# A change to a kernel

A Trainium2 kernel in raw Bass. Each change is traced through the code before it is run; then its result is given, and at the end why.

## The inputs

From the reference program:

~~~python
kernel_name = 'mk_pixart_resid_d4_seqx_r8_b17e47'
~~~

The reference program's inputs, by name, type and shape:

~~~text
x: float32 [8, 256, 128]
ctx_1024: float32 [8, 1601, 128]
condB_tau: float32 [8]
fside_BxS2_0: float32 [8, 1601]
condB_pt: float32 [8]
_lenS2: int32 [8]
L0_xcond_Wq: float32 [128, 128]
L0_xcond_bq: float32 [128]
L0_xcond_Wk: float32 [128, 128]
L0_xcond_bk: float32 [128]
L0_xcond_Wv: float32 [128, 128]
L0_xcond_bv: float32 [128]
L0_xcond_Wo: float32 [128, 128]
L0_xcond_bo: float32 [128]
L0_ffn_w1: float32 [512, 128]
L0_ffn_w2: float32 [128, 512]
L1_xcond_Wq: float32 [128, 128]
L1_xcond_bq: float32 [128]
L1_xcond_Wk: float32 [128, 128]
L1_xcond_bk: float32 [128]
L1_xcond_Wv: float32 [128, 128]
L1_xcond_bv: float32 [128]
L1_xcond_Wo: float32 [128, 128]
L1_xcond_bo: float32 [128]
L1_ffn_gate_w: float32 [8, 128]
L1_ffn_w1: float32 [8, 512, 128]
L1_ffn_w2: float32 [8, 128, 512]
L1_ffn_w3: float32 [8, 512, 128]
L2_xcond_W_a: float32 [128, 128]
L2_xcond_W_c: float32 [128, 256]
L2_ffn_gate_w: float32 [8, 128]
L2_ffn_gate_up_proj: float32 [8, 128, 256]
L2_ffn_down_proj: float32 [8, 128, 128]
L3_xcond_Wq: float32 [128, 128]
L3_xcond_bq: float32 [128]
L3_xcond_Wk: float32 [128, 128]
L3_xcond_bk: float32 [128]
L3_xcond_Wv: float32 [128, 128]
L3_xcond_bv: float32 [128]
L3_xcond_Wo: float32 [128, 128]
L3_xcond_bo: float32 [128]
L3_ffn_norm_scale: float32 [128]
L3_ffn_w_router: float32 [8, 128]
L3_ffn_w_up: float32 [8, 512, 128]
L3_ffn_w_down: float32 [8, 128, 256]
~~~

## The kernel

This version passes the check below. Parts that the changes do not touch are left out, as marked.

~~~python
from contextlib import ExitStack
import concourse.bass as bass
from concourse import mybir
from concourse.alu_op_type import AluOpType as ALU
F32 = mybir.dt.float32
F32R = mybir.dt.float32r
BF16 = mybir.dt.bfloat16
U32 = mybir.dt.uint32
I32 = mybir.dt.int32
ACT = mybir.ActivationFunctionType
AX = mybir.AxisListType
B, S, D = 8, 256, 128
L = 1601
H, DK = 16, 8
P = 128
TILES = B * S // P
TOK = B * S
QT = S // P
KC = -(-L // P)
LAST = L - (KC - 1) * P
G, J = 4, 4
ROWS = J * DK
E = 8
LN_EPS, RMS_EPS, L2_EPS, Q_EPS = 1e-5, 1e-6, 1e-9, 1e-5
ROUND = 1.5 * 2.0 ** 23
# ... lines 26 to 36 stand in the diff
    _at = GUARD_START + _k * UNITS // GUARD_TILES
    GUARD_AT.setdefault(_at % UNITS, []).append((1 if _at >= 0 else 2, _k))
assert GUARD_START + (GUARD_TILES - 1) * UNITS // GUARD_TILES < MAX_AT
EARLY = [k for tiles in GUARD_AT.values() for ahead, k in tiles if ahead == 2]
def guard_tiles(unit, g, last):
# ... lines 42 to 49 stand in the diff
    out, n = [], 0
    for g in range(G):
        here = {}
        for unit, item in SIDE[g]:
            if first and g == 0 and item in ("T", "AT", "WO"):
                continue
            if last and (item[0] in "KV" or (item == "Q" and g >= 2) or (item == "R" and g == 3)):
                continue
            here[unit] = (item, n)
            n += 1
        out.append(here)
    return out, n
# ... lines 62 to 74 stand in the diff
    top = ExitStack()
    def sb(name, shape, dt=F32, ctx=top):
        return ctx.enter_context(nc.sbuf_tensor(name, shape, dt))
    def psum(name, shape, ctx):
        return ctx.enter_context(nc.psum_tensor(name, shape, F32))
    def sem(name, ctx=top):
        return ctx.enter_context(nc.semaphore(name))
    with top:
        m = {
            "x": sb("x_sb", [P, TOK]),
            "xnT": sb("xnT", [P, TOK]),
            "ident": sb("ident", [P, P]),
            "qmask": sb("qmask", [P, J]),
            "shiftmask": sb("shiftmask", [P, J]),
            "restmask": sb("restmask", [P, J]),
            "tau": sb("tau_all", [P, B]),
            "nm": sb("nm", [P, QT, 32]),
        }
        split = nc.dram_tensor("delta_split", (2, B, L), F32, kind="Internal").ap()
        setup(nc, t, m, split, sem, sb)
        for layer in (0, 1):
            norm(nc, t, m, f"L{layer}a", False)
            attention(nc, t, m, split, layer)
            if layer == 0:
                quantised_ffn(nc, t, m)
            else:
# ... lines 101 to 111 left out
def setup(nc, t, m, split, sem, sb):
    with ExitStack() as ctx:
# ... lines 114 to 133 left out
        def _(dve):
# ... lines 135 to 138 left out
            nc.vector.memset(m["nm"][:, :, :], 0.0).then_inc(stepped, 1)
            dve.wait_ge(stepped, 3)
            nc.vector.memset(m["nm"][:, :, J:J + 2], 1.0).then_inc(stepped, 1)
# ... lines 142 to 155 left out
def norm(nc, t, m, tag, rms, xn=None):
    with ExitStack() as ctx:
        def sb(name, shape, dt=F32):
            return ctx.enter_context(nc.sbuf_tensor(f"{tag}_{name}", shape, dt))
# ... lines 160 to 185 left out
        def _(dve):
# ... lines 187 to 192 left out
            done(nc.vector.tensor_reduce(total, x3, axis=AX.X, op=ALU.add))
# ... lines 194 to 196 left out
            done(nc.vector.tensor_reduce(total, square3, axis=AX.X, op=ALU.add))
# ... lines 198 to 201 left out
            if rms:
                dve.wait_ge(squared, 2)
                done(nc.vector.tensor_reduce(total, square3, axis=AX.X, op=ALU.add))
# ... lines 205 to 237 left out
                last.then_inc(turned, 1)
def attention(nc, t, m, split, layer):
    tag = f"L{layer}"
    with ExitStack() as ctx:
        def sb(name, shape, dt=F32):
            return ctx.enter_context(nc.sbuf_tensor(f"{tag}_{name}", shape, dt))
        sems = []
        def sem(name):
            sems.append(ctx.enter_context(nc.semaphore(f"{tag}_{name}")))
            return sems[-1]
        def psum(name, shape):
            return ctx.enter_context(nc.psum_tensor(f"{tag}_{name}", shape, F32))
        ident = m["ident"]
        wq = sb("wq", [P, G, 3, ROWS])
        wk, wv, wo = sb("wk", [P, D]), sb("wv", [P, D]), sb("wo", [P, D])
        bq = sb("bq", [3 * ROWS, G])
        taubq = sb("taubq", [3 * ROWS, G, B])
        bk = sb("bk", [P, 1])
        bv, bo = sb("bv", [P, D]), sb("bo", [P, D])
        ctxT = sb("ctxT", [P, L])
        kfull = sb("kfull", [P, L])
        khigh, klow = sb("khigh", [P, L], F32R), sb("klow", [P, L], F32R)
        kst = [sb(f"kst{g}", [P, L], F32R) for g in range(G)]
        qst = [sb(f"qst{g}", [P, J, S], F32R) for g in range(G)]
        tq = [sb(f"tq{i}", [3 * ROWS, S]) for i in range(2)]
        tqh = sb("tqh", [3 * ROWS, S], F32R)
# ... lines 264 to 278 stand in the diff
        ctx_in = sem("ctx_in")
        kst_in = [sem(f"kst_in{g}") for g in range(G)]
        side_ready, side_taken = sem("side_ready"), sem("side_taken")
        guard_scored, guard_reduced = sem("guard_scored"), sem("guard_reduced")
        scores_ready, exp_done, pv_done = sem("scores_ready"), sem("exp_done"), sem("pv_done")
        o_taken = sem("o_taken")
        max_ready, shift_ready = sem("max_ready"), sem("shift_ready")
        kfull_ready, khigh_ready, klow_ready = sem("kfull_ready"), sem("khigh_ready"), sem("klow_ready")
        tq_ready, tq_high, tq_split = sem("tq_ready"), sem("tq_high"), sem("tq_split")
        qst_ready = sem("qst_ready")
        rcp_ready, att_done, attb_ready, attT_ready = sem("rcp_ready"), sem("att_done"), sem("attb_ready"), sem("attT_ready")
        wo_taken, x_added = sem("wo_taken"), sem("x_added")
        vx_ready, vx_cleared, spread_turn, split_turn = (
            sem("vx_ready"), sem("vx_cleared"), sem("spread_turn"), sem("split_turn"))
        taubq_ready, kst_cleared = sem("taubq_ready"), sem("kst_cleared")
        ctx.callback(clear, nc, sems)
        block = ctx.enter_context(nc.Block())
        LOADS = 3 * G + 3 + 1 + 1 + 2
        def step(b, g):
            return b * G + g
        def keys(c):
            return slice(c * P, c * P + chunk_rows(c))
        @block.sync
        def _(sp):
            for g in range(G):
                for r in range(3):
                    sp.dma_start(wq[:, g, r, :], t[f"{tag}_WqT"][:, g * ROWS:(g + 1) * ROWS]).then_inc(w_in, 16)
            for name, where in (("Wk", wk), ("Wv", wv), ("Wo", wo)):
                sp.dma_start(where[:, :], t[f"{tag}_{name}T"]).then_inc(w_in, 16)
# ... lines 308 to 313 left out
            def fill_stack(b, g):
                rows = slice(g * ROWS, (g + 1) * ROWS)
                for r, part in enumerate((khigh, klow, khigh)):
                    sp.dma_start(kst[g][r * ROWS:(r + 1) * ROWS, :].bitcast(F32), part[rows, :].bitcast(F32)).then_inc(kst_in[g], 16)
                sp.dma_start(kst[g][100:102, :].bitcast(F32), split[:, bass.ds(b, 1), :].rearrange("a o l -> (a o) l")).then_inc(kst_in[g], 16)
            load_context(0)
            sp.wait_ge(klow_ready, 1)
            sp.wait_ge(kst_cleared, G)
            for g in range(G):
                fill_stack(0, g)
            def batch(b, first, last):
                if not first:
                    sp.wait_ge(scores_ready, step(b, 0) * UNITS)
# ... lines 327 to 329 left out
                sp.wait_ge(side_ready, 8 if first else side_base(b, first, last) - AFTER_V3)
                load_context(b + 1)
                sp.wait_ge(klow_ready, b + 2)
                sp.wait_ge(scores_ready, step(b, 1) * UNITS)
                fill_stack(b + 1, 0)
                for g in (1, 2):
                    sp.wait_ge(scores_ready, step(b, g + 1) * UNITS)
# ... lines 337 to 343 left out
        def _(pe):
            def wait_side(n):
                pe.wait_ge(side_taken, n)
            def item(name, b, g, n):
                if not (name == "K0" and isinstance(n, int) and n == 0):
# ... lines 349 to 352 left out
                        pe.wait_ge(ctx_in, 16 * b + 32)
                    width = min(512, L - 512 * c)
                    last = nc.tensor.matmul(side[:, 0:width], wk[:, :], ctxT[:, 512 * c:512 * c + width], start=True, stop=True)
                elif name[0] == "V":
                    v = int(name[1])
                    for i, c in enumerate(range(4 * v, min(4 * v + 4, KC))):
                        last = nc.tensor.matmul(side[0:chunk_rows(c), i * P:(i + 1) * P], ctxT[:, keys(c)], wv[:, :], start=True, stop=True)
                elif name == "Q":
                    g2, b2 = (g + 2) % G, b + (g + 2) // G
                    last = nc.tensor.matmul(side[0:3 * ROWS, 0:S], wq[:, g2, :, :].rearrange("p r c -> p (r c)"),
                                            m["xnT"][:, bass.ds(b2 * S, S)], start=True, stop=True)
                elif name == "R":
                    pe.wait_ge(max_ready, step(b, g) + 2)
                    for q in range(QT):
                        last = nc.tensor.matmul(side[96:128, q * P:(q + 1) * P], nm[:, q, :], ident[:, :], start=True, stop=True)
                elif name == "T":
                    pe.wait_ge(o_taken, step(b, g))
                    for q in range(QT):
                        last = nc.tensor.transpose(side[:, q * P:(q + 1) * P], osb[:, q * P:(q + 1) * P], ident[:, :])
                elif name == "AT":
                    pe.wait_ge(attb_ready, b)
                    for q in range(QT):
                        last = nc.tensor.transpose(side[:, q * P:(q + 1) * P], attb[:, q, :], ident[:, :])
                elif name == "WO":
                    pe.wait_ge(attT_ready, b)
                    for q in range(QT):
# ... lines 379 to 393 stand in the diff
                for j in range(J):
                    last = nc.tensor.matmul(o_ps[32 * j:32 * j + 32, 0:S], vx[0:n, g * J + j, c, :],
                                            probs[(2 * g + 2 * c + j // 2) % 4][0:n, j % 2 * S:(j % 2 + 1) * S],
                                            start=c == 0, stop=c == KC - 1)
                last.then_inc(pv_done, 2)
            pe.wait_ge(w_in, LOADS * 16)
            for n, name in enumerate(["K0", "K1", "K2", "K3", "V0", "V1", "V2", "V3"]):
                item(name, -1, 1, n)
            for n, s in ((8, 0), (9, 1)):
                item("Q", 0, s - 2, n)
            pe.wait_ge(kst_in[0], 64)
            pe.wait_ge(qst_ready, 2)
            for k in range(GUARD_TILES):
                guard(0, 0, k)
            item("R", 0, -1, 10)
            pe.wait_ge(kst_in[1], 64)
            pe.wait_ge(qst_ready, 4)
            for k in sorted(EARLY):
                guard(1, 1, k)
            def batch(b, first, last):
                items, _ = side_items(first, last)
                base = side_base(b, first, last)
                for g in range(G):
                    s = step(b, g)
                    for u in range(UNITS):
                        if u in items[g]:
                            name, n = items[g][u]
                            item(name, b, g, base + n)
                        for ahead, k in guard_tiles(u, g, last):
                            g1, b1 = (g + ahead) % G, b + (g + ahead) // G
                            if k == 0:
                                pe.wait_ge(kst_in[g1], 64 * b1 + 64)
                                pe.wait_ge(qst_ready, 2 * (s + ahead) + 2)
# ... lines 427 to 436 stand in the diff
                            if u == LAG:
                                pe.wait_ge(vx_ready, s + 1)
                                if not (first and g == 0):
                                    pe.wait_ge(o_taken, s)
                            values(s, g, (u - LAG) // 2)
                        elif u == 1 and not (first and g == 0):
                            values(s - 1, (g - 1) % G, KC - 1)
            batch(0, True, False)
            with pe.Fori(1, B - 1) as b:
                batch(b, False, False)
            batch(B - 1, False, True)
            values(B * G - 1, G - 1, KC - 1)
            n = SIDE_START + N_FIRST + N_MID * (B - 2) + N_LAST
            for i, name in enumerate(("T", "AT", "WO")):
                item(name, B, 0, n + i)
        @block.scalar
        def _(act):
            def item(name, b, g, n):
                if name[0] in "KVQ" or name == "AT":
                    act.wait_ge(side_ready, n + 1)
                if name[0] == "K":
                    c = int(name[1])
                    width = min(512, L - 512 * c)
                    if c == 0 and not (isinstance(b, int) and b == -1):
                        act.wait_ge(klow_ready, b + 1)
                    nc.scalar.activation(kfull[:, 512 * c:512 * c + width], side[:, 0:width], ACT.Identity,
# ... lines 463 to 465 left out
                elif name[0] == "V":
                    v = int(name[1])
                    if v == 0:
                        act.wait_ge(vx_cleared, 2) if isinstance(b, int) and b == -1 else act.wait_ge(vx_ready, b * G + G)
# ... lines 470 to 474 left out
                elif name == "Q":
                    g2, b2 = (g + 2) % G, b + (g + 2) // G
                    s2 = step(b, g) + 2
                    if not (isinstance(s2, int) and s2 < 2):
# ... lines 479 to 483 left out
                    nc.scalar.sem_inc(side_taken, 1)
                elif name == "AT":
                    if not (isinstance(b, int) and b == 1):
                        act.wait_ge(wo_taken, b - 1)
                    nc.scalar.activation(attT[:, :], side[:, 0:S], ACT.Copy).then_inc(attT_ready, 1)
                    act.wait_ge(attT_ready, b)
                    nc.scalar.sem_inc(side_taken, 1)
            def take_output(s):
                act.wait_ge(pv_done, s * UNITS + UNITS)
                if not (isinstance(s, int) and s == 0):
                    act.wait_ge(att_done, s)
                nc.scalar.activation(osb[:, :], o_ps[:, 0:S], ACT.Copy).then_inc(o_taken, 1)
            act.wait_ge(w_in, LOADS * 16)
            act.wait_ge(taubq_ready, 1)
            for n, name in enumerate(["K0", "K1", "K2", "K3", "V0", "V1", "V2", "V3"]):
                item(name, -1, 1, n)
            for n, s in ((8, 0), (9, 1)):
                item("Q", 0, s - 2, n)
            def batch(b, first, last):
                items, _ = side_items(first, last)
                base = side_base(b, first, last)
                for g in range(G):
                    s = step(b, g)
                    for u in range(UNITS):
                        c = u // 2
                        act.wait_ge(scores_ready, s * UNITS + u + 1)
# ... lines 510 to 516 stand in the diff
                        if u in items[g]:
                            name, n = items[g][u]
                            item(name, b, g, base + n)
            batch(0, True, False)
            with act.Fori(1, B - 1) as b:
                batch(b, False, False)
            batch(B - 1, False, True)
            take_output(B * G - 1)
            item("AT", B, 0, SIDE_START + N_FIRST + N_MID * (B - 2) + N_LAST + 1)
        @block.vector
        def _(dve):
            def item(name, b, g, n):
                if name == "R":
                    g1 = (g + 1) % G
                    dve.wait_ge(side_ready, n + 1)
                    nc.vector.tensor_tensor(qst[g1][96:128, :, :], side[96:128, None, 0:S].to_broadcast([32, J, S]),
                                            m["shiftmask"][96:128, :, None].to_broadcast([32, J, S]), ALU.mult)\
                        .then_inc(shift_ready, 1)
                    dve.wait_ge(shift_ready, step(b, g) + 2)
                    nc.vector.sem_inc(side_taken, 1)
                elif name == "T":
                    g0 = (g - 1) % G
                    s0 = step(b, g) - 1
                    dve.wait_ge(side_ready, n + 1)
                    turned = side[:, 0:S].rearrange("p (q j r) -> p q j r", q=QT, r=32)
                    nc.vector.reciprocal(rcp[:, :, :], turned[:, :, :, DK]).then_inc(rcp_ready, 1)
                    dve.wait_ge(rcp_ready, s0 + 1)
                    if g0 == 0 and not (isinstance(b, int) and b == 0):
                        dve.wait_ge(attb_ready, b)
                    for q in range(QT):
                        last = nc.vector.tensor_tensor(att[:, q, g0 * ROWS:(g0 + 1) * ROWS].rearrange("p (j e) -> p j e", e=DK),
                                                       turned[:, q, :, 0:DK], rcp[:, q, :, None].to_broadcast([P, J, DK]), ALU.mult)
                    last.then_inc(att_done, 1)
                    dve.wait_ge(att_done, s0 + 1)
                    nc.vector.sem_inc(side_taken, 1)
                    if g0 == G - 1:
                        nc.vector.tensor_tensor(attb[:, :, :], att[:, :, :], bv[:, None, :].to_broadcast([P, QT, D]), ALU.add)\
                            .then_inc(attb_ready, 1)
                elif name == "WO":
                    dve.wait_ge(side_ready, n + 1)
                    nc.vector.tensor_tensor(wotmp[:, :].rearrange("p (q d) -> p q d", q=QT), side[:, 0:S].rearrange("p (q d) -> p q d", q=QT),
                                            bo[:, None, :].to_broadcast([P, QT, D]), ALU.add).then_inc(wo_taken, 1)
                    dve.wait_ge(wo_taken, b)
                    nc.vector.sem_inc(side_taken, 1)
# ... lines 561 to 576 stand in the diff
            last.then_inc(taubq_ready, 1)
# ... lines 578 to 588 stand in the diff
                for g in range(G):
# ... lines 590 to 596 stand in the diff
                            name, n = items[g][u]
                            item(name, b, g, base + n)
            batch(0, True, False)
            with dve.Fori(1, B - 1) as b:
                batch(b, False, False)
            batch(B - 1, False, True)
            n = SIDE_START + N_FIRST + N_MID * (B - 2) + N_LAST
            item("T", B, 0, n)
            item("WO", B, 0, n + 2)
        @block.gpsimd
        def _(pool):
            def spread(b, g, stacks):
                pool.wait_ge(qst_ready, 2 * stacks)
                if not (isinstance(b, int) and b == 0 and g == 0):
                    pool.wait_ge(vx_ready, step(b, g))
                nc.gpsimd.sem_inc(spread_turn, 1)
                nc.gpsimd.tensor_copy(vx[:, g * J:(g + 1) * J, :, 0:DK],
                                      vc[:, :, g * ROWS:(g + 1) * ROWS].rearrange("p c (j e) -> p j c e", e=DK)).then_inc(vx_ready, 1)
            def stack(b, g):
                g2, s2 = (g + 2) % G, step(b, g) + 2
                x, low = tq[g2 % 2], slice(2 * ROWS, 3 * ROWS)
                pool.wait_ge(tq_ready, s2 + 1)
                if not (isinstance(s2, int) and s2 < G):
                    pool.wait_ge(scores_ready, (s2 - 3) * UNITS)
                if not (isinstance(s2, int) and s2 == 0):
                    pool.wait_ge(qst_ready, 2 * s2)
                if g >= 0:
                    pool.wait_ge(vx_ready, G * b + G)
# ... lines 625 to 630 left out
                nc.gpsimd.tensor_tensor(qst[g2][96:128, :, :], m["ident"][96:128, None, 0:1].to_broadcast([32, J, S]),
                                        m["restmask"][96:128, 1:2, None].to_broadcast([32, J, S]), ALU.add).then_inc(qst_ready, 1)
                pool.wait_ge(qst_ready, 2 * s2 + 1)
                nc.gpsimd.tensor_tensor(qst[g2][0:3 * ROWS, :, :], tq[g2 % 2][:, None, :].to_broadcast([3 * ROWS, J, S]),
                                        m["qmask"][0:3 * ROWS, :, None].to_broadcast([3 * ROWS, J, S]), ALU.mult).then_inc(qst_ready, 1)
            def split_keys(b, stacks):
                pool.wait_ge(kfull_ready, 4 * b + 8)
                if not (isinstance(b, int) and b == -1):
# ... lines 639 to 654 left out
            for g in range(G):
                spread(0, g, 2)
            def batch(b, first, last):
                items, _ = side_items(first, last)
                base = side_base(b, first, last)
                for g in range(G):
                    if g == 0 and not first:
                        pool.wait_ge(pv_done, step(b, 0) * UNITS)
                        spread(b, 3, G * b + 2)
                    if not (last and g >= 2):
                        stack(b, g)
                    if g == 1 and not last:
                        split_keys(b, G * b + 4)
                    if g == 3 and not last:
                        n = [n for here in items for name, n in here.values() if name == "V3"][0]
                        pool.wait_ge(side_taken, base + n + 1)
                        for i in range(3):
                            pool.wait_ge(pv_done, step(b, i + 1) * UNITS)
                            spread(b + 1, i, G * b + 6)
# ... lines 674 to 677 left out
def quantised_ffn(nc, t, m):
# ... lines 679 to 681 left out
    with outer:
# ... lines 683 to 685 left out
        def sb(name, shape, dt=F32):
            return ctx.enter_context(nc.sbuf_tensor(f"q_{name}", shape, dt))
# ... lines 688 to 691 left out
        def psum(name, shape, dt=F32):
            return ctx.enter_context(nc.psum_tensor(f"q_{name}", shape, dt))
# ... lines 694 to 707 left out
        xT_ps = psum("xT_ps", [P, TOK], BF16)
        h_ps = [psum(f"h_ps{i}", [P, HID]) for i in range(2)]
        t_ps = [psum(f"t_ps{i}", [P, 1024], BF16) for i in range(2)]
        y_ps = [psum(f"y_ps{i}", [P, 512]) for i in range(2)]
# ... lines 712 to 751 left out
        def _(dve):
# ... lines 753 to 761 left out
            done(nc.vector.tensor_reduce(amax[:, :], sc3, axis=AX.X, op=ALU.max))
# ... lines 763 to 781 left out
            def pair(b, first):
                for i in range(2):
# ... lines 784 to 786 left out
                    nc.vector.tensor_reduce(q[:, 0:1], h[i][:, :], axis=AX.X, op=ALU.max, apply_absolute_value=True).then_inc(hstep, 1)
# ... lines 788 to 820 left out
        def _(pe):
# ... lines 822 to 827 left out
            pe.wait_ge(stepped, FINAL_STEP)
            pe.wait_ge(xqT_ready, 1)
            def pair(b, first):
                for i in range(2):
                    n = 2 * b + i
                    if not first:
                        pe.wait_ge(gelu_done, n - 1)
                    nc.tensor.matmul(h_ps[i][:, :], xqT[:, bass.ds(n * P, P)], wq[:, 0, :], start=True, stop=True).then_inc(h_ready, 1)
                for i in range(2):
                    n = 2 * b + i
                    pe.wait_ge(hq_ready, n + 1)
                    if not first:
                        pe.wait_ge(hqT_ready, n - 1)
                    for c in range(HC):
                        last = nc.tensor.transpose(t_ps[i][:, c * P:(c + 1) * P], hq[i][:, c * P:(c + 1) * P], identb[:, :])
                    last.then_inc(turned, 1)
                for i in range(2):
                    n = 2 * b + i
                    pe.wait_ge(hqT_ready, n + 1)
                    if not first:
                        pe.wait_ge(x_added, n - 1)
                    for c in range(HC):
                        last = nc.tensor.matmul(y_ps[i][:, 0:D], hqT[i][:, c * P:(c + 1) * P], wq[:, 1, c * P:(c + 1) * P],
                                                start=c == 0, stop=c == HC - 1)
                    last.then_inc(y_ready, 1)
            pair(0, True)
# ... lines 854 to 862 stand in the diff
    with ExitStack() as ctx:
        def sb(name, shape, dt=F32):
            return ctx.enter_context(nc.sbuf_tensor(f"{tag}_{name}", shape, dt))
        sems = []
        def sem(name):
            sems.append(ctx.enter_context(nc.semaphore(f"{tag}_{name}")))
            return sems[-1]
        gate = sb("gate", [P, E])
        number = sb("number", [P, E])
        score, share, other = (sb(n, [P, TILES, E]) for n in ("score", "share", "other"))
        pair = sb("pair", [P, TILES, 2 * E], F32R)
        best, where = sb("best", [P, TILES, 8]), sb("where", [P, TILES, 8], U32)
        wheref = sb("wheref", [P, TILES, 2])
        small = sb("small", [P, 6, TILES])
        a, b_, c_, w1, w2, d_ = (small[:, i, :] for i in range(6))
        s_ps = ctx.enter_context(nc.psum_tensor(f"{tag}_s_ps", [P, TILES * E], F32))
        t_ps = [ctx.enter_context(nc.psum_tensor(f"{tag}_t_ps{i}", [P, 512], F32)) for i in range(4)]
        loaded, scored, stepped, raised, turned, x_high_ready, x_low_ready, w_high_ready, w_low_ready = (
            sem(n) for n in ("loaded", "scored", "stepped", "raised", "turned", "x_high_ready", "x_low_ready", "w_high_ready", "w_low_ready"))
        w_in = [sem(f"w_in{i}") for i in range(stages)]
        softmax_first = layer == 2
        ctx.callback(clear, nc, sems)
        block = ctx.enter_context(nc.Block())
        @block.sync
        def _(sp):
            sp.dma_start(gate[:, :], t[f"L{layer}_gateT"]).then_inc(loaded, 16)
            sp.dma_start(number[:, :], t["numbers"][None, 0:E].to_broadcast([P, E])).then_inc(loaded, 16)
            load(sp, 0, early, w_in, w_low_ready)
# ... lines 891 to 894 left out
        def _(dve):
# ... lines 896 to 906 left out
            done(nc.vector.tensor_copy(score[:, :, :], s_ps[:, :].rearrange("p (n e) -> p n e", e=E)))
            if softmax_first:
                done(nc.vector.tensor_reduce(a, score[:, :, :], axis=AX.X, op=ALU.max))
                done(nc.vector.tensor_tensor(score[:, :, :], score[:, :, :], wide(a), ALU.subtract))
                dve.wait_ge(raised, 1)
                done(nc.vector.tensor_reduce(a, other[:, :, :], axis=AX.X, op=ALU.add))
                done(nc.vector.reciprocal(b_, a))
                done(nc.vector.tensor_tensor(score[:, :, :], other[:, :, :], wide(b_), ALU.mult))
            for i in range(TILES):
                last = nc.vector.max(best[:, i, :], score[:, i, :])
            done(last)
            for i in range(TILES):
                last = nc.vector.max_index(where[:, i, :], best[:, i, :], score[:, i, :])
# ... lines 920 to 941 left out
            numbers = number[:, None, :].to_broadcast([P, TILES, E])
# ... lines 943 to 954 left out
        def _(pool):
            for e in range(early):
# ... lines 957 to 960 left out
        def _(act):
            nc.scalar.activation(x_high[:, :], m["xnT"][:, :], ACT.Copy).then_inc(x_high_ready, 1)
            act.wait_ge(stepped, steps_to_raise)
            if softmax_first:
                nc.scalar.activation(other[:, :, :], score[:, :, :], ACT.Exp).then_inc(raised, 1)
            else:
                nc.scalar.activation(c_, a, ACT.Exp).then_inc(raised, 1)
            for e in range(early):
# ... lines 969 to 983 left out
def experts(nc, t, m, layer):
    shape = MIXTURES[layer]
    NC, tag = shape["chunks"], f"e{layer}"
    W = EXPERT_TOK
    GROUPS = TOK // W
    V = E * NC
# ... lines 990 to 993 left out
    assert V % BUFS == 0 and E % BUFS == 0 and V >= 8 and GROUPS >= 3
    outer = ExitStack()
    with outer:
        ctx = outer
        def sb(name, shape_, dt=F32):
            return ctx.enter_context(nc.sbuf_tensor(f"{tag}_{name}", shape_, dt))
# ... lines 1000 to 1008 left out
        def split_high(e, start, w_in, ready):
            loads = sum(i % STAGES == e % STAGES for i in range(start, e + 1))
# ... lines 1011 to 1016 left out
        early = shape["early"]
        route(nc, t, m, layer, shares, x_high, x_low, early, STAGES, load, split_high, split_low)
# ... lines 1019 to 1022 left out
        def psum(name):
            return ctx.enter_context(nc.psum_tensor(f"{tag}_{name}", [P, W], F32))
# ... lines 1025 to 1027 left out
        gated = [sb(f"gated{i}", [P, W]) for i in range(2)]
# ... lines 1029 to 1031 left out
        y_ps, t_ps = psum("y_ps"), psum("t_ps")
        share_ps, g_ps, l_ps = ([psum(f"{n}{i}") for i in range(2)] for n in ("share_ps", "g_ps", "l_ps"))
# ... lines 1034 to 1049 left out
        def _(sp):
            sp.dma_start(select[:, :, :], t["select"]).then_inc(select_in, 16)
            load(sp, early, E, w_in, w_low_ready)
            sp.wait_ge(select_in, 16)
        @block.tensor
        def _(pe):
# ... lines 1056 to 1060 left out
            def share(r, e):
                if not (isinstance(r, int) and r == 0 and e < 2):
                    pe.wait_ge(xc_ready, r * E + e - 1)
                nc.tensor.matmul(share_ps[e % 2][:, :], select_rounded[:, e % E, :], shares[:, tokens(r, e)], start=True, stop=True).then_inc(share_ready, 1)
            def product_down(v, n):
                e, c = v // NC, v % NC
                pe.wait_ge(hid_low_ready, n + 1)
                product(y_ps[:, :], weights(e, shape["down"] + c * P), (hid_high[v % BUFS][:, :], hid_low[v % BUFS][:, :]),
                        v == 0, v == V - 1).then_inc(down_done, 1)
# ... lines 1070 to 1076 left out
            def group(r, first, last):
                x = x_high[:, tokens(r, 0)], x_low[:, tokens(r, 0)]
                for v in range(V):
                    e, c, n = v // NC, v % NC, r * V + v
                    if first and c == 0 and e >= early:
                        pe.wait_ge(w_low_ready, e - early + 1)
                    if not (first and v < 2):
                        pe.wait_ge(silu_done, n - 1)
                    at = shape["gated"] + c * P
# ... lines 1086 to 1090 left out
                    at = shape["linear"] + c * P
# ... lines 1092 to 1097 left out
                    if not (first and v < 2):
                        product_down((v - 2) % V, n - 2)
                    if v == 3 and not first:
                        turn(r - 1, isinstance(r, int) and r == 1)
# ... lines 1102 to 1108 left out
            for v in (V - 2, V - 1):
                product_down(v, (GROUPS - 1) * V + v)
            turn(GROUPS - 1, False)
        @block.scalar
        def _(act):
            def input_high(r, e):
                f = r * E + e
                act.wait_ge(xc_ready, f + 1)
                if not (isinstance(r, int) and r == 0 and e < BUFS):
# ... lines 1118 to 1124 left out
            def take_y(r, first):
                act.wait_ge(down_done, (r + 1) * V)
# ... lines 1127 to 1129 left out
            def group(r, first, last):
                for v in range(V):
                    n = r * V + v
# ... lines 1133 to 1135 left out
                    nc.scalar.activation(gated[v % 2][:, :], g_ps[v % 2][:, :], ACT.Silu).then_inc(silu_done, 1)
                    if first and v % NC == 0 and early + v // NC < E:
                        split_high(early + v // NC, early, w_in, w_high_ready)
# ... lines 1139 to 1141 left out
                    if not (first and v == 0):
                        hidden_high((v - 1) % V, n - 1, not (first and v - 1 < BUFS))
                    if v == 1 and not first:
                        take_y(r - 1, isinstance(r, int) and r == 1)
# ... lines 1146 to 1152 left out
            hidden_high(V - 1, GROUPS * V - 1, True)
            take_y(GROUPS - 1, False)
        @block.gpsimd
        def _(pool):
# ... lines 1157 to 1161 left out
            def group(r, first, last):
                for e in range(E):
                    if first and early + e < E:
                        pool.wait_ge(w_high_ready, e + 1)
                        split_low(early + e, w_low_ready)
# ... lines 1167 to 1173 left out
        def _(dve):
            def scale_input(r, e):
                f = r * E + e
                dve.wait_ge(share_ready, f + 1)
                if not (isinstance(r, int) and r == 0 and e < 2):
# ... lines 1179 to 1187 left out
            def group(r, first, last):
                for v in range(V):
                    e, c, n = v // NC, v % NC, r * V + v
# ... lines 1191 to 1194 left out
                    nc.vector.tensor_tensor(hid[v % 2][:, :], gated[v % 2][:, :], l_ps[v % 2][:, :], ALU.mult).then_inc(hid_ready, 1)
                    if c == 0 and not (last and e + AHEAD >= E):
                        scale_input(r, e + AHEAD)
                    if not (first and v == 0):
                        hidden_low((v - 1) % V, n - 1)
# ... lines 1200 to 1206 left out
            hidden_low(V - 1, GROUPS * V - 1)
            add(GROUPS - 1)
def local_attention(nc, t, m):
    WINDOW, POWER, MASKED = 16.0, 128.0, 1e9
    with ExitStack() as ctx:
# ... lines 1212 to 1215 left out
        def sb(name, shape, dt=F32):
            return ctx.enter_context(nc.sbuf_tensor(f"w_{name}", shape, dt))
        def psum(name, cols):
            return ctx.enter_context(nc.psum_tensor(f"w_{name}", [P, cols], F32))
        wa, wc = sb("wa", [P, D]), sb("wc", [P, 2, D])
        number = sb("number", [P, L])
# ... lines 1222 to 1230 left out
        after, valid, below = sb("after", [P, L]), sb("valid", [P, L]), sb("below", [P, L])
        aT = sb("aT", [P, S])
        masked = [sb(f"masked{i}", [P, L]) for i in range(QT)]
        alT = sb("alT", [P, KC, S])
        stat = [sb(f"stat{i}", [P, 4]) for i in range(QT)]
        cT, hT = sb("cT", [P, S]), sb("hT", [P, S])
        s_ps = psum("s_ps", 2048)
        t_ps = [psum(f"t_ps{i}", 512) for i in range(2)]
        c_ps, o_ps = psum("c_ps", 512), psum("o_ps", 512)
# ... lines 1240 to 1251 left out
        def take_turned(copy, q, i, **more):
            chunks = range(4 * i, min(4 * i + 4, KC))
            n = len(chunks) * P
            rows = P if i < TURNS - 1 else LAST
            return copy(alT[0:rows, 4 * i:4 * i + len(chunks), q * P:(q + 1) * P],
# ... lines 1257 to 1260 left out
        def _(sp):
            sp.dma_start(wa[:, :], t["L2_xcond_W_a"]).then_inc(w_in, 16)
            sp.dma_start(wc[:, :, :], t["L2_WcT"].rearrange("(a p) o -> p a o", p=P)).then_inc(w_in, 16)
            sp.dma_start(number[:, :], t["numbers"][None, :].to_broadcast([P, L])).then_inc(w_in, 16)
# ... lines 1265 to 1286 left out
        def _(pool):
            def keys(n, first):
                pool.wait_ge(ctx_in, 16 * n + 16)
                pool.wait_ge(valid_ready, n + 1)
                if not first:
                    pool.wait_ge(scored, 2 * n)
                nc.gpsimd.tensor_tensor(ctxv[:, :], ctxT[:, :], valid[:, :], ALU.mult).then_inc(keys_ready, 1)
                pool.wait_ge(keys_ready, n + 1)
# ... lines 1295 to 1305 left out
            keys(0, True)
            values(0, True)
            with pool.Fori(1, B) as n:
                keys(n, False)
                values(n, False)
        @block.vector
        def _(dve):
# ... lines 1313 to 1328 left out
            def window(n, first):
                for i, column in enumerate((start, end)):
# ... lines 1331 to 1334 left out
                nc.vector.tensor_scalar(after[:, :], number[:, :], bounds[:, 0:1], None, ALU.is_ge).then_inc(after_ready, 1)
# ... lines 1336 to 1339 left out
                nc.vector.scalar_tensor_tensor(valid[:, :], number[:, :], bounds[:, 1:2], after[:, :], ALU.is_le, ALU.mult).then_inc(valid_ready, 1)
# ... lines 1341 to 1395 left out
            for q in range(QT):
                mask(0, q, True)
            for q in range(QT):
# ... lines 1399 to 1407 left out
        def _(act):
            act.wait_ge(stepped, FIRST_STEPS)
            nc.scalar.activation(gauss[:, :, :], gauss[:, :, :], ACT.Exp, scale=-1.0 / POWER).then_inc(gauss_ready, 1)
# ... lines 1411 to 1413 left out
            def exp(n, q):
                act.wait_ge(minus_ready, 2 * n + q + 1)
                nc.scalar.activation(masked[q][:, :], masked[q][:, :], ACT.Exp, bias=stat[q][:, 1:2],
# ... lines 1417 to 1423 left out
            def batch(b, first, last):
# ... lines 1425 to 1431 left out
                if not (isinstance(b, int) and b >= B - 2):
# ... lines 1433 to 1443 left out
        def _(pe):
# ... lines 1445 to 1460 left out
            def turn(b, q, first):
                n = 2 * b + q
                pe.wait_ge(aligned, n + 1)
                for i in range(TURNS):
                    if i >= 2 or not first:
                        pe.wait_ge(alT_ready[i % 2], 2 * n + i // 2)
                    for k, c in enumerate(range(4 * i, min(4 * i + 4, KC))):
                        rows = chunk_rows(c)
                        last = nc.tensor.transpose(t_ps[i % 2][0:rows, k * P:(k + 1) * P], masked[q][:, c * P:c * P + rows], m["ident"][:, :])
                    last.then_inc(turned, 1)
            def batch(b, first, last):
                if not last:
                    scores(b + 1, 0, False)
                for q in range(QT):
# ... lines 1475 to 1482 left out
                for c in range(KC):
                    rows = chunk_rows(c)
# ... lines 1485 to 1490 left out
                for q in range(QT):
                    final = nc.tensor.transpose(c_ps[:, q * P:(q + 1) * P], hT[:, q * P:(q + 1) * P], m["ident"][:, :])
                final.then_inc(o_turned, 1)
                if not (isinstance(b, int) and b >= B - 2):
# ... lines 1495 to 1504 left out
def kernel(**inputs):
# ... lines 1506 to 1511 left out
    for layer in (0, 1, 3):
        for w in ("Wq", "Wk", "Wv", "Wo"):
            arrays[f"L{layer}_{w}T"] = a[f"L{layer}_xcond_{w}"].T
        arrays[f"L{layer}_bq_rows"] = np.tile(a[f"L{layer}_xcond_bq"].reshape(G, ROWS).T, (3, 1))
        for v in ("bk", "bv", "bo"):
            arrays[f"L{layer}_xcond_{v}"] = a[f"L{layer}_xcond_{v}"]
    arrays["L0_w1T"], arrays["L0_w2T"] = a["L0_ffn_w1"].T, a["L0_ffn_w2"].T
    arrays["L2_WcT"] = a["L2_xcond_W_c"].T
# ... lines 1520 to 1522 left out
    arrays["L1_gateT"], arrays["L2_gateT"], arrays["L3_gateT"] = a["L1_ffn_gate_w"].T, a["L2_ffn_gate_w"].T, a["L3_ffn_w_router"].T
    for layer, up, down in (
            (1, np.concatenate([a["L1_ffn_w1"], a["L1_ffn_w3"]], axis=1).transpose(2, 0, 1), a["L1_ffn_w2"].transpose(0, 2, 1)),
            (2, a["L2_ffn_gate_up_proj"].transpose(1, 0, 2), a["L2_ffn_down_proj"]),
            (3, a["L3_ffn_w_up"].transpose(2, 0, 1), a["L3_ffn_w_down"].transpose(0, 2, 1))):
        arrays[f"L{layer}_experts"] = np.concatenate([up, by_chunk(down)], axis=2)
    row = np.arange(P)
    arrays["ident"] = np.eye(P, dtype=np.float32)
    arrays["qmask"] = (row[:, None] % ROWS // DK == np.arange(J)).astype(np.float32)
    shift = np.zeros((P, J), np.float32)
    shift[96:96 + J] = -np.eye(J)
    shift[100:102] = 1.0
    arrays["shiftmask"] = shift
    rest = np.zeros((P, J), np.float32)
    rest[96:96 + J, 0] = 1.0
# ... lines 1538 to 1552 left out
~~~

## The check

Each version is built for the chip and then run in the instruction-level simulator with its race detector on. The run must end, and the outputs must be finite and agree with the reference within bounds. A version can fail by a data race, a semaphore race, a deadlock, NaN or inf, wrong values, a read of memory that it has not written, or a refusal by the build. The simulator fills memory that was never written with NaN and refuses most reads of bytes that still belong to an earlier tile. The race detector takes semaphore waits and drains, with what follows from them, as order. Queue order serves between TensorE's matmuls and transposes, except in the row-tile case below; on another engine it does not order a compute instruction's write after an earlier compute instruction's read, whatever the distance. It also counts as data races, when nothing orders them, two engines on one PSUM bank and 32-partition quadrant, reads included; two matmuls from different row tiles of one tiling mode into one bank and quadrant; and two Pool instructions in which different Q7 cores both read or both write the same 16 partitions, the cores being counted from each operand's start partition. A wait on an engine's compute instruction covers its earlier compute instructions. Most reads of SBUF or PSUM bytes last written under another tensor's name are refused, padding included.

## Change 1, to the kernel above

~~~diff
--- before.py
+++ after.py
@@ -26,11 +26,12 @@
 EXPERT_TOK = 512
 UNITS = KC * 2
 LAG = 3
-GUARD_TILES = J * QT * 2
+BANKS = 3
 RUN = 2 * -(-L // 8)
 RUNS = [i * (L - RUN) // 3 for i in range(4)]
+GUARD_TILES = J * QT * len(RUNS)
 assert all(b - a <= RUN for a, b in zip(RUNS, RUNS[1:])) and RUNS[-1] + RUN == L
-GUARD_START = -7
+GUARD_START = -8
 MAX_AT = 18
 GUARD_AT = {}
 for _k in range(GUARD_TILES):
@@ -42,8 +43,8 @@
     return [(ahead, k) for ahead, k in GUARD_AT.get(unit, []) if not (last and g + ahead >= G)]
 SIDE = {
     0: [(2, "Q"), (6, "T"), (9, "AT"), (12, "WO"), (21, "R")],
-    1: [(2, "Q"), (6, "T"), (8, "K0"), (10, "K1"), (12, "K2"), (14, "K3"), (21, "R")],
-    2: [(2, "Q"), (6, "T"), (8, "V0"), (10, "V1"), (12, "V2"), (14, "V3"), (21, "R")],
+    1: [(2, "Q"), (5, "T"), (8, "K0"), (11, "K1"), (14, "K2"), (17, "K3"), (21, "R")],
+    2: [(2, "Q"), (5, "T"), (8, "V0"), (11, "V1"), (14, "V2"), (17, "V3"), (21, "R")],
     3: [(2, "Q"), (6, "T"), (21, "R")],
 }
 def side_items(first, last):
@@ -62,13 +63,18 @@
 SIDE_START = 4 + 4 + 2 + 1
 N_FIRST, N_MID = side_items(True, False)[1], side_items(False, False)[1]
 N_LAST = side_items(False, True)[1]
-AFTER_V3 = sum(item[0] != "V" for unit, item in SIDE[2] if unit > 14) + len(SIDE[3])
+AFTER_V3 = len(SIDE[2]) - 1 - [item for _, item in SIDE[2]].index("V3") + len(SIDE[3])
 def side_base(b, first, last):
     if first:
         return SIDE_START
     if last:
         return SIDE_START + N_FIRST + N_MID * (B - 2)
     return SIDE_START + N_FIRST - N_MID + b * N_MID
+def freed(number, place, per_batch):
+    if place >= BANKS:
+        return number - BANKS + 1
+    before = max(i for i in range(per_batch) if i % BANKS == place)
+    return number - place - per_batch + before + 1
 def chunk_rows(c):
     return LAST if c == KC - 1 else P
 def build(nc, t, out):
@@ -264,15 +270,15 @@
         vc = sb("vc", [P, KC, D])
         vx = sb("vx", [P, H, KC, 32])
         probs = [sb(f"probs{i}", [P, 2 * S]) for i in range(4)]
-        partmax = sb("partmax", [P, QT, J, 2])
+        partmax = sb("partmax", [P, QT, J, len(RUNS)])
         nm = m["nm"]
         osb = sb("osb", [P, S])
         rcp = sb("rcp", [P, QT, J])
         att, attb = sb("att", [P, QT, D]), sb("attb", [P, QT, D])
         attT = sb("attT", [P, S])
         wotmp = sb("wotmp", [P, S])
-        guard_ps = [psum(f"guard{i}", [P, 1024]) for i in range(2)]
-        score_ps = [psum(f"score{i}", [P, 512]) for i in range(2)]
+        guard_ps = [psum(f"guard{i}", [P, 512]) for i in range(BANKS)]
+        score_ps = [psum(f"score{i}", [P, 512]) for i in range(BANKS)]
         o_ps = psum("o_ps", [P, 512])
         side = psum("side", [P, 512])
         w_in = sem("w_in")
@@ -379,15 +385,12 @@
                         last = nc.tensor.matmul(side[:, q * P:(q + 1) * P], attT[:, q * P:(q + 1) * P], wo[:, :], start=True, stop=True)
                 last.then_inc(side_ready, 1)
             def guard(s, g, k):
-                j, q, half = k // (2 * QT), k // 2 % QT, k % 2
-                if k >= 2:
-                    pe.wait_ge(guard_reduced, s * GUARD_TILES + k - 1)
-                elif not (isinstance(s, int) and s == 0):
-                    pe.wait_ge(guard_reduced, s * GUARD_TILES + k - 1)
-                for i, start in enumerate(RUNS[2 * half:2 * half + 2]):
-                    last = nc.tensor.matmul(guard_ps[half][:, i * 512:i * 512 + RUN], qst[g][:, j, q * P:(q + 1) * P],
-                                            kst[g][:, start:start + RUN], start=True, stop=True)
-                last.then_inc(guard_scored, 1)
+                j, q, run = k // (len(RUNS) * QT), k // len(RUNS) % QT, k % len(RUNS)
+                place = g * GUARD_TILES + k
+                if not (isinstance(s, int) and s == 0 and place < BANKS):
+                    pe.wait_ge(guard_reduced, freed(s * GUARD_TILES + k, place, G * GUARD_TILES))
+                nc.tensor.matmul(guard_ps[place % BANKS][:, 0:RUN], qst[g][:, j, q * P:(q + 1) * P],
+                                 kst[g][:, RUNS[run]:RUNS[run] + RUN], start=True, stop=True).then_inc(guard_scored, 1)
             def values(s, g, c):
                 pe.wait_ge(exp_done, s * UNITS + 2 * c + 2)
                 n = chunk_rows(c)
@@ -427,10 +430,11 @@
                             guard(s + ahead, g1, k)
                         if u == 0:
                             pe.wait_ge(shift_ready, s + 1)
-                        if not (first and g == 0 and u < 2):
-                            pe.wait_ge(exp_done, s * UNITS + u - 1)
+                        place = g * UNITS + u
+                        if not (first and place < BANKS):
+                            pe.wait_ge(exp_done, freed(s * UNITS + u, place, G * UNITS))
                         c, pair = u // 2, u % 2
-                        nc.tensor.matmul(score_ps[u % 2][0:chunk_rows(c), :], kst[g][:, keys(c)],
+                        nc.tensor.matmul(score_ps[place % BANKS][0:chunk_rows(c), :], kst[g][:, keys(c)],
                                          qst[g][:, 2 * pair:2 * pair + 2, :].rearrange("p j q -> p (j q)"),
                                          start=True, stop=True).then_inc(scores_ready, 1)
                         if u >= LAG and u % 2:
@@ -510,7 +514,7 @@
                         if not (first and g == 0 and u < 4):
                             act.wait_ge(pv_done, s * UNITS + u - 3 + (u % 2 == 0))
                         n = chunk_rows(c)
-                        nc.scalar.activation(probs[(2 * g + u) % 4][0:n, :], score_ps[u % 2][0:n, :], ACT.Exp,
+                        nc.scalar.activation(probs[(2 * g + u) % 4][0:n, :], score_ps[(g * UNITS + u) % BANKS][0:n, :], ACT.Exp,
                                              scale=float(DK) ** -0.5).then_inc(exp_done, 1)
                         if u == 1 and not (first and g == 0):
                             take_output(s - 1)
@@ -561,16 +565,16 @@
                     xs = m["x"][:, bass.ds((b - 1) * S, S)]
                     nc.vector.tensor_tensor(xs, xs, wotmp[:, :], ALU.add).then_inc(x_added, 1)
                     dve.wait_ge(x_added, b)
-            def reduce(s, k):
-                j, q, half = k // (2 * QT), k // 2 % QT, k % 2
+            def reduce(s, g, k):
+                j, q, run = k // (len(RUNS) * QT), k // len(RUNS) % QT, k % len(RUNS)
                 if k == 0 and not (isinstance(s, int) and s == 0):
                     dve.wait_ge(max_ready, s)
                 dve.wait_ge(guard_scored, s * GUARD_TILES + k + 1)
-                nc.vector.tensor_reduce(partmax[:, q, j, half:half + 1], guard_ps[half][:, :].rearrange("p (i k) -> p i k", i=2)[:, :, 0:RUN], axis=AX.XY, op=ALU.max)\
+                nc.vector.tensor_reduce(partmax[:, q, j, run:run + 1], guard_ps[(g * GUARD_TILES + k) % BANKS][:, 0:RUN], axis=AX.X, op=ALU.max)\
                     .then_inc(guard_reduced, 1)
             def join(s):
                 dve.wait_ge(guard_reduced, s * GUARD_TILES + GUARD_TILES)
-                nc.vector.tensor_tensor(nm[:, :, 0:J], partmax[:, :, :, 0], partmax[:, :, :, 1], ALU.max).then_inc(max_ready, 1)
+                nc.vector.tensor_reduce(nm[:, :, 0:J], partmax[:, :, :, :], axis=AX.X, op=ALU.max).then_inc(max_ready, 1)
             dve.wait_ge(w_in, LOADS * 16)
             for g in range(G):
                 last = nc.vector.tensor_scalar(taubq[:, g, :], m["tau"][0:3 * ROWS, :], bq[:, g:g + 1], None, ALU.mult)
@@ -578,11 +582,11 @@
             for g in range(G):
                 nc.vector.tensor_copy(kst[g][96:128, :], m["restmask"][96:128, 0:1].to_broadcast([32, L])).then_inc(kst_cleared, 1)
             for k in range(GUARD_TILES):
-                reduce(0, k)
+                reduce(0, 0, k)
             join(0)
             item("R", 0, -1, 10)
             for k in sorted(EARLY):
-                reduce(1, k)
+                reduce(1, 1, k)
             def batch(b, first, last):
                 items, _ = side_items(first, last)
                 base = side_base(b, first, last)
@@ -590,7 +594,7 @@
                     s = step(b, g)
                     for u in range(UNITS):
                         for ahead, k in guard_tiles(u, g, last):
-                            reduce(s + ahead, k)
+                            reduce(s + ahead, (g + ahead) % G, k)
                         if u == MAX_AT and not (last and g == G - 1):
                             join(s + 1)
                         if u in items[g]:
@@ -854,9 +858,9 @@
             with pe.Fori(1, B) as b:
                 pair(b, False)
 MIXTURES = {
-    1: dict(chunks=4, gated=0, linear=512, down=1024, early=3),
+    1: dict(chunks=4, gated=0, linear=512, down=1024, early=2),
     2: dict(chunks=1, gated=0, linear=128, down=256, early=E),
-    3: dict(chunks=2, gated=256, linear=0, down=512, early=E),
+    3: dict(chunks=2, gated=256, linear=0, down=512, early=6),
 }
 def route(nc, t, m, layer, shares, x_high, x_low, early, stages, load, split_high, split_low):
     tag = f"r{layer}"
~~~

### Trace

1. Hunks in order.
 - Constants: BANKS=3, GUARD_TILES now J·QT·len(RUNS), GUARD_START from -7 to -8; MAX_AT stays 18. This alters GUARD_AT, EARLY and guard_tiles.
 - SIDE: T to unit 5 in g 1 and 2, K and V items spaced by 3.
 - AFTER_V3 reformulated; new `freed`.
 - Buffers: partmax's last dim becomes 4; guard_ps three one-bank tensors, score_ps three.
 - PE `guard`: one matmul per tile, bank place % 3, waits on guard_reduced.
 - PE scores: bank place % 3, waits on exp_done through freed.
 - ACT exp: reads score_ps by the same place.
 - DVE `reduce` and `join`: axis X, rotating bank, join as a reduce over four maxima.
 - DVE prologue and batch: calls take g.
 - MIXTURES: early 3 to 2 for layer 1, E to 6 for layer 3.

2. Constants. L=1601, so KC=13, UNITS=26, LAST=65. RUN=2·201=402. RUNS=[0, 399, 799, 1199]; the gaps 399, 400, 400 do not exceed 402, and 1199+402=1601, so both conditions of the assert hold. GUARD_TILES=4·2·4=32. RUNS is defined before GUARD_TILES uses it.

3. PSUM space. Guard 3 + score 3 + o_ps 1 + side 1 = 8 banks, against 4+2+1+1=8 before. Each matmul writes 402 or 512 fp32 columns, within the 512 of one 2 KiB bank. partmax grows from 64 to 128 bytes per partition, which is small.

4. Placement of guard tiles. `_at = -8 + k*26//32`. k=0: -8, k=1: -8, k=2: -7, k=3: -6, k=4: -5, k=5 and 6: -4, k=7: -3, k=8: -2, k=9: -1, k=10: 0, k=31: -8+25=17. The assert 17 < 18 holds. Modulo 26, k=0 and k=1 land at unit 18 with ahead 2; k=9 lands at 25. EARLY is 0..9. Before the change k=0 landed at unit 19. Unit 18 is also MAX_AT, so does the order inside that unit still work?

5. DVE at unit 18. The loop body reads: `for ahead, k in guard_tiles(u, g, last): reduce(s + ahead, (g + ahead) % G, k)` and only afterwards `if u == MAX_AT and not (last and g == G - 1): join(s + 1)`. In reduce: `if k == 0 and not (isinstance(s, int) and s == 0): dve.wait_ge(max_ready, s)`. The increment of max_ready is in join: `.then_inc(max_ready, 1)`.
 - Prologue: 32 reduces of step 0, then join(0), so max_ready=1. Item R. Then reduce(1, 1, 0) waits for max_ready ≥ 1, which holds; k=1..9 follow.
 - batch(0), g=0, s=0: units 0 to 17 reduce k=10..31 of step 1. With ahead 1 the argument is 1 and k is never 0, so there is no max_ready wait.
 - u=18: guard_tiles gives (2,0), (2,1). reduce(2, 2, 0) issues `dve.wait_ge(max_ready, 2)`. max_ready is 1. The increment to 2 belongs to join(1), which stands behind this wait on the same in-order queue.
 
6. Could some other instruction raise max_ready to 2? The printed attention code increments it in join alone; PE only waits on it in item R, `pe.wait_ge(max_ready, step(b, g) + 2)`. The DVE section of batch is printed continuously around the loop. So DVE never passes. The old start at unit 19 came one unit after join at 18, which met the wait; the assert looks only at the last tile, not at the first, and does not refuse the build.

7. Does the run reach this point? PE guard(1,1,k): place=32+k, freed=(32+k)-2, the count after tile n-3 is reduced; correct for three banks. In step 0, guard places 0..2 go without waits, place 3 waits for 1. Reduce waits `guard_scored` ≥ k+1; each tile now increments once, so this matches. PE in batch 0: scores places 0..2 free, place 3 waits exp_done ≥ 1; ACT exp for place p reads bank p%3. Values at u=3 need exp_done ≥ 2, issued after scores 0..3; fine. T at g=0 is skipped in the first batch. Nothing seen here stops DVE earlier.

8. Wrap in freed, for completeness. Scores, period 104: place 0 has before=102 and gives number-1; place 1 has 103 and gives number-1; place 2 has 101 and gives number-4, the count after the previous occupant of bank 2. Guard, period 128: before is 126, 127, 125, giving the same numbers. The PSUM reuse is ordered, so no bank conflict precedes the stall.

9. Join's new operand: partmax [P,2,4,4] reduced on X gives [P,2,4] into nm[:, :, 0:J]; the VectorE reads and writes SBUF, which is legal, and the wait for 32·(s+1) covers all four columns. AFTER_V3 = 7-1-5+3 = 4, equal to the old 1+3. The T move to unit 5 stays after take_output at unit 1. The lines that consume `early` for loads are partly left out; they lie in later layers, after the stall.

10. Consequence of step 5: PE continues until a wait on guard_reduced for step 2's tiles or until item R at unit 21, which needs max_ready ≥ 2. ACT and Pool then starve behind PE. No schedule avoids it, since both the wait and its only increment sit on the DVE queue in the wrong order.

11. Weighing: the bank rotation and counts hold; the one fault found is certain and is met in layer 0, batch 0, group 0, unit 18. The forecast is a deadlock on max_ready.

Verdict before the run: it deadlocks (chance of passing: 2 in 100).

### Result

The version deadlocked.

~~~text
DeadlockException: Deadlock detected!
simulate(): machine quiescent with 9 timeline(s) still parked — deadlock:
  Core 0: DVE waits for an instruction of its own.
  The program has branches, so an instruction said to be still to come may never run.
  Core 0: DVE is stuck at I-4953 (EventSemaphore, just before kernel.py:573): L0_max_ready (Sem123) is 1 and must be >= 2. DVE I-4958 (TensorReduce, kernel.py:577) would add 1, but comes 3 instructions after this wait, on the same engine; 10 more instructions would add to it.
  Core 0: PE is stuck at I-582 (Matmult, kernel.py:392): L0_guard_reduced (Sem118) is 64 and must be >= 65. DVE I-4954 (TensorReduce, kernel.py:573) would add 1, but comes 1 instruction after I-4953, where DVE is stuck; 319 more instructions would add to it.
  Core 0: PL is stuck at I-6150 (EventSemaphore, just before kernel.py:631): L0_tq_ready (Sem128) is 3 and must be >= 4. ACT I-3493 (Activation, kernel.py:484) would add 1, but comes 20 instructions after I-3463, where ACT is stuck; 8 more instructions would add to it.
  Core 0: ACT is stuck at I-3463 (EventSemaphore, just before kernel.py:517): L0_scores_ready (Sem119) is 20 and must be >= 21. PE I-584 (Matmult, kernel.py:437) would add 1, but comes 1 instruction after I-582, where PE is stuck; 291 more instructions would add to it.
  Core 0: SP is stuck at I-235 (EventSemaphore, just before kernel.py:323): L0_klow_ready (Sem127) is 1 and must be >= 2. PL I-6168 (TensorTensor, kernel.py:649) would add 1, but co
~~~

## Trying a fix

Step 5 holds: DVE is stuck at I-4953, the k == 0 wait of reduce(2, 2, 0) for L0_max_ready >= 2, while I-4958, join(1), is 3 instructions behind it. GUARD_START = -8 put tiles 0 and 1 on unit 18, MAX_AT. The join has to precede the reduces of its own unit.

~~~diff
--- before.py
+++ after.py
@@ -594,8 +594,8 @@
                     s = step(b, g)
                     for u in range(UNITS):
+                        if u == MAX_AT and not (last and g == G - 1):
+                            join(s + 1)
                         for ahead, k in guard_tiles(u, g, last):
                             reduce(s + ahead, (g + ahead) % G, k)
-                        if u == MAX_AT and not (last and g == G - 1):
-                            join(s + 1)
                         if u in items[g]:
                             name, n = items[g][u]
~~~

Tile 31 of step s + 1 falls on unit 17, so at unit 18 join(s + 1) finds all 32 maxima queued before it and raises max_ready to s + 2, which tile 0 of step s + 2 awaits. PE reaches R only at unit 21. No count or space changes. The main risk is a fault that the stall hid: the lowered early values in the expert layers, whose loading lines are partly left out. Chance of passing: 85 in 100.

The patched version passed the check.

The run confirms that `join(s + 1)` ahead of the reduces of unit 18 lets every semaphore wait be met, and that no fault was hidden behind the stall; the patched version was not run on a chip. The patch cures the fault and keeps every line of the change. The lower `early` values passed along with the rest, not tested alone. `GUARD_START = -9` would put tile 0 on unit 17, before the join, and the assert would still hold; a bound on the first tile belongs beside it.

## Why change 1 failed

A wait cannot be met by an increment behind it on its own queue. The Trainium skill's "Debugging Trainium Hangs" names an unsatisfiable set of semaphore waits as a usual cause of hangs, and its "PSUM — Partial Sum Buffer" gives VectorE a strict FIFO queue, so a chip would hang too (not run). Before the change `GUARD_START = -7` protected these lines: tile 0 fell on unit 19, one unit after the join.

The trace in hindsight. Step 5 decided it, after step 4 placed k=0 and k=1 at unit 18; step 6 closed the way out, since `join` alone raises `max_ready`. Step 10 left open where PE stops: the result settles it at the wait on `guard_reduced` for 65, before item R at unit 21. The patched version passed, which supports the bank rotation and `freed` of steps 7 and 8 in the simulator. Step 9 noted that the uses of `early` rest partly on left-out lines; the pass covers them as well.

To carry over. When a schedule constant moves work to an earlier unit, check whether the increment it waits for comes from the same engine's queue, and if so that the incrementing instruction is still issued first, in an earlier unit or earlier in the loop body of the same unit; an assert on the last tile says nothing of the first.
